# A change to a kernel

A Trainium2 kernel in raw Bass. Each change is traced through the code before it is run; then its result is given, and at the end why.

## The inputs

The reference program's inputs, by name, type and shape:

~~~text
L0_attn_x: float32 [16, 256, 128]
L0_attn_Wq: float32 [128, 128]
L0_attn_bq: float32 [128]
L0_attn_Wk: float32 [128, 128]
L0_attn_bk: float32 [128]
L0_attn_Wv: float32 [128, 128]
L0_attn_bv: float32 [128]
L0_attn_Wo: float32 [128, 128]
L0_attn_bo: float32 [128]
L0_ffn_wqkv: float32 [2, 128, 1536]
L0_ffn_q_scale: float32 [2, 64]
L0_ffn_k_scale: float32 [2, 64]
L0_ffn_wo: float32 [2, 512, 128]
L0_ffn_ln_g: float32 [2, 128]
L0_ffn_ln_b: float32 [2, 128]
L0_ffn_w1: float32 [2, 128, 682]
L0_ffn_b1: float32 [2, 682]
L0_ffn_w2: float32 [2, 341, 128]
L0_ffn_b2: float32 [2, 128]
~~~

## The kernel

This version passes the check below. Parts that the changes do not touch are left out, as marked.

~~~python
from contextlib import ExitStack
import numpy as np
import concourse.bass as bass
from concourse import mybir
F32 = mybir.dt.float32
F32R = mybir.dt.float32r
BF16 = mybir.dt.bfloat16
ALU = mybir.AluOpType
ACT = mybir.ActivationFunctionType
AX = mybir.AxisListType.X
AXY = mybir.AxisListType.XY
P = 128
SEQS, T, C = 16, 256, 128
TILES = T // P
STREAMS = 4
ROUNDS = SEQS // STREAMS
LAYERS = 2
LOCAL_HEADS, LOCAL_D = 8, 64
WINDOW = 64
INNER = LOCAL_HEADS * LOCAL_D
HID = int(C * 4 * 2 / 3)
FULL_HEADS, FULL_D = 16, 8
PAD_D = 32
CHUNKS = INNER // P
HALF = C // 2
HID_ROWS = [min(P, HID - P * n) for n in range((HID + P - 1) // P)]
HC = len(HID_ROWS)
EPS = 1e-5
NORM_FLOOR = 1e-12
MASKED = -1e30
STACKED = (0, 1, 2)
LOW_BLOCK = (1, 2)
FULL_SCALE = float(np.float32(1.0) / np.sqrt(np.float32(FULL_D)))
UNIT = 4
BLOCKS_MAX = 12
# ... lines 36 to 41 stand in the diff
          ("D", "from_full"), ("A", 0), ("D", "mid"), ("A", 1), ("D", "leave")]
LEAVE = 10
EARLY = 1
DENSE_LAYER = {"mid": 0, "to_full": 1, "leave": 1}
QKV_LAYER = {"enter": 0, "mid": 1, "from_full": 0}
def is_full(phase):
    return PHASES[phase][1] == "full"
def heads_of(phase):
    return FULL_HEADS if is_full(phase) else LOCAL_HEADS
def units_of(phase):
    return heads_of(phase) // UNIT
# ... lines 53 to 80 left out
PE, ACTE, DVE, POOL = range(4)
# ... lines 82 to 102 left out
URGENT = {"LNH": -0.35, "NORM": -0.15, "LNT": 14.99, "W1": 4.0, "W2": -16.05, "XADD": -2.72, "WO": 16.68, "WOF":
          53.25, "SPLIT": 4.18, "STATE": 38.05, "LNX": 8.51, "X": 0.04, "N": -0.24, "T": -2.46, "V": 14.39, "VAL":
          4.99, "VALF": 2.43, "R": -5.16, "QF": 18.66}
def passes(step):
    kind, _, ph, n = step
    if kind == "S":
        return [(PE, (0.62 if n % 3 else 0.77) if is_full(ph) else 1.06)]
# ... lines 110 to 118 stand in the diff
    if engine == ACTE:
        return {"X": "Exp", "W1": "Gelu"}.get(kind)
    if engine != PE:
        return None
    if kind == "S":
        return "32x128" if is_full(ph) else "64x64"
    if kind == "V":
        return "128x32" if is_full(ph) else "128x64"
    return "128x128"
def unit_of(step):
    kind, s, ph, n = step
    if kind in ("X", "T"):
        n //= banks_of_unit(ph)
    elif kind == "S":
        n = n // 3 if is_full(ph) else n
    return ("N", s, ph, n)
def banks_scored(step):
    _, s, ph, n = step
    return [("X", s, ph, n)] if is_full(ph) else [("X", s, ph, 2 * n), ("X", s, ph, 2 * n + 1)]
# ... lines 138 to 143 stand in the diff
    first = {}
    at = 0
    for turn in turns:
        first[turn] = at
        at += heads_of(turn[1])
    age, lines = {}, {"S": [], "X": [], "N": [], "T": [], "V": []}
    for s, ph in turns:
        n_units, per = units_of(ph), banks_of_unit(ph)
        counts = {"S": n_units * (per if is_full(ph) else 1), "X": n_units * per, "N": n_units, "T": n_units * per, "V": n_units}
        for kind, n in counts.items():
# ... lines 154 to 157 left out
    for s, ph in dense:
# ... lines 159 to 166 left out
    after = {}
    def wait(step, part, other, other_part=-1, more=0.0):
        after.setdefault((step, part), []).append((other, other_part % len(passes(other)), more))
    w2_before = None
    for start, front, back in parts:
# ... lines 172 to 178 left out
        for n, x in enumerate(front):
            age[x] = start + FRONT_AT + FRONT_SHIFT[x[2]] + SPACING * n
            if n and x[0] != "W1":
                wait(x, 0, front[n - 1])
            elif n:
                wait(x, 0, [y for y in front if y[0] == "LNT"][0])
        for n, x in enumerate(back):
            age[x] = start + BACK_AT + BACK_SHIFT[x[2]] + SPACING * n
            wait(x, 0, front[-1])
            if x[0] == "R":
                wait(x, 0, ("Q",) + x[1:])
        s, ph = front[0][1:3]
        if ph == 0 and s >= STREAMS:
            wait(front[0], 0, ("XADD", s - STREAMS, LEAVE, 0), more=STORING)
        elif ph:
            for u in range(units_of(ph - 1)):
                wait(front[0], 0, ("V", s, ph - 1, u))
        if ("S", s, ph + 1, 0) in age:
            for x in back:
                wait(("S", s, ph + 1, 0), 0, x)
                if x[0] == "VAL":
                    wait(("V", s, ph + 1, 0), 0, x, more=SHIFT)
        gates = [x for x in front if x[0] == "W1"]
        if gates:
            if w2_before is not None:
                wait(gates[0], 0, w2_before, 0)
            w2_before = [x for x in front if x[0] == "W2"][0]
            wait(gates[0], 1, gates[-1], 0)
            for x, y in zip(gates[1:], gates):
                wait(x, 1, y, 1)
    banks = lines["X"]
    for x in lines["S"]:
        for y in banks_scored(x):
            wait(y, 0, x)
            if banks.index(y) >= SCORE_BANKS:
# ... lines 214 to 219 stand in the diff
            before = earlier_unit[unit_of(x)]
# ... lines 221 to 232 stand in the diff
        wait(x, 2, ropes[u])
    for x, before in zip(ropes[SQUARES:], ropes):
        wait(x, 1, before, 2)
    for x, before in zip(lines.get("QF", [])[1:], lines.get("QF", [])):
        wait(x, 1, before, 2)
    waiting = [[] for _ in range(4)]
    for line in lines.values():
        for n, x in enumerate(line):
            for part, (engine, _) in enumerate(passes(x)):
                if part:
                    wait(x, part, x, part - 1)
                elif n:
                    wait(x, 0, line[n - 1], 0)
                waiting[engine].append((age[x] - (URGENT.get(x[0], 0.0) if engine != PE else 0.0), x, part))
# ... lines 247 to 249 left out
def lay_out(waiting, after):
# ... lines 251 to 253 left out
    while any(waiting):
        best = None
        for engine in range(4):
            choice = None
            for entry in waiting[engine][:60]:
                _, x, part = entry
# ... lines 260 to 285 left out
        start, engine, entry, bank = best
        _, x, part = entry
# ... lines 288 to 327 left out
ORDER, PE_ORDER, ACT_ORDER, DVE_ORDER, POOL_ORDER, BANK_OF, DONE_AT = lay_out(*plan(
# ... lines 329 to 331 left out
    BANK_OF[_step] = (_n % (POOL_BANKS - 1), None)
_FILLS = [x for x in PE_FIRST if x[0] in POOLED]
for _n, _step in enumerate(_FILLS[POOL_BANKS - 1:]):
    BANK_OF[_step] = (BANK_OF[_step][0], _FILLS[_n])
def served():
    at = {x: DONE_AT[x, 1] for x in ORDER if x[0] == "VAL"}
    at.update({x: DONE_AT[x, 1] for x in ORDER if x[0] == "XADD" and x[2] == LEAVE})
    at.update({x: DONE_AT[x, 0] for x in ORDER if x[0] == "COPY" and x[1] + STREAMS < SEQS})
    return sorted(at, key=lambda x: at[x])
# ... lines 341 to 350 left out
SCORE_NO = {y: n for n, y in enumerate(y for x in PE_ORDER if x[0] == "S" for y in banks_scored(x))}
SCORED_AT = {n: x for x, n in SCORE_NO.items()}
UNIT_NO = {x: n for n, x in enumerate(x for x in DVE_ORDER if x[0] == "N")}
UNIT_AT = {n: x for x, n in UNIT_NO.items()}
def ropes_before(back):
    out = {}
    for order in (PE_FIRST, PE_ORDER):
        ropes = [x for x in order if x[0] == "Q"]
        out.update(zip(ropes[back:], ropes))
    return out
ROPE_BEFORE = ropes_before(ROPES)
SQUARES_BEFORE = ropes_before(SQUARES)
def high_before():
# ... lines 364 to 369 stand in the diff
def unit_before(step):
    return UNIT_AT.get(UNIT_NO[unit_of(step)] - UNITS_KEPT)
def emits(step):
    kind = step[0]
# ... lines 374 to 382 stand in the diff
        "LNX": {"vector_step": 1, "var_ready": 1, "pool_step": 1, "rstd_ready": 1},
        "NORM": {"normed": 1},
        "LNT": {"high_ready": 1, "split_ready": 1},
        "W1": {"gelu_ready": 1, "hidden_ready": 1},
        "W2": {"state_ready": 1},
        "WOF": {"state_ready": 1},
# ... lines 389 to 394 left out
        "R": {"qk_ready": 1},
        "QF": {"high_parts": 1, "stacked": 1},
    }[kind].copy()
    if kind in DENSE:
        out["bank_filled"] = 1
    return out
RELEASES = {"WO": "state_ready", "NORM": "normed", "LNT": "split_ready", "W1": "hidden_ready",
# ... lines 402 to 414 stand in the diff
    for order, names in zip(orders, COUNTED):
        for step in order:
            for name, n in emits(step).items():
                if name in names and n:
                    total[name] += n
# ... lines 420 to 423 left out
def macaron(nc: bass.Bass, a, out):
    with ExitStack() as ctx:
        def sb(name, shape, dt=F32):
            return ctx.enter_context(nc.sbuf_tensor(name, shape, dt))
        def psum(name):
            return ctx.enter_context(nc.psum_tensor(name, [P, 512], F32))
        def sem(name):
            return ctx.enter_context(nc.semaphore(name))
# ... lines 432 to 436 left out
        wf_lo = sb("wf_lo", [P, 3, FULL_HEADS * PAD_D], F32R)
        wo = sb("wo", [P, LAYERS, CHUNKS, C])
        w2 = sb("w2", [P, LAYERS, HC, C])
        wof = sb("wof", [P, CHUNKS, C])
        lng = sb("lng", [P, LAYERS])
        lnb = sb("lnb", [P, LAYERS])
        b1 = sb("b1", [P, LAYERS, 2 * HC])
# ... lines 444 to 449 stand in the diff
        rope = sb("rope", [P, LAYERS, TILES, 2, 2, LOCAL_D])
# ... lines 451 to 461 stand in the diff
        x_sb = per_stream("x_sb", [P, TILES, C])
        state = per_stream("state", [P, T + 1])
        normal = per_stream("normal", [P, TILES, C])
        y_t = [x[:].rearrange("p t c -> p (t c)") for x in normal]
        bn = per_stream("bn", [P, TILES, 6])
        mean_var = per_stream("mean_var", [P, TILES, 2])
        var_eps = per_stream("var_eps", [P, TILES])
# ... lines 469 to 472 left out
        sums = sb("sums", [P, ROPES, LOCAL_HEADS])
# ... lines 474 to 486 left out
        with ExitStack() as setup:
            def staged(name, shape):
                return setup.enter_context(nc.sbuf_tensor(name, shape, F32))
# ... lines 490 to 499 left out
        o_full = [x[:].rearrange("p t (c q) -> p (t c) q", q=T) for x in between]
# ... lines 501 to 506 left out
        probs = sb("probs", [P, UNITS_KEPT, BLOCKS_MAX, P])
        turned = sb("turned", [P, UNITS_KEPT, BLOCKS_MAX * P])
        ps_scores = [psum(f"ps_scores{n}") for n in range(SCORE_BANKS)]
        ps_pool = [psum(f"ps_pool{n}") for n in range(POOL_BANKS)]
        ps_fold = ps_pool[POOL_BANKS - 1]
        entry_loaded = sem("entry_loaded")
        w_loaded = sem("w_loaded")
        f_loaded = sem("f_loaded")
# ... lines 515 to 523 left out
        sems = {name: sem(name) for name in TOTAL}
        def count(name, step, back=0):
            if step in NTH_FIRST.get(name, {}):
                return NTH_FIRST[name][step] - back
            return START[name] + NTH[name][step] - back
        def later(name, steps):
            return max(count(name, x) for x in steps)
        block = ctx.enter_context(nc.Block())
        x_dram = a["L0_attn_x"].rearrange("s (t p) c -> s p t c", p=P)
# ... lines 533 to 541 stand in the diff
        @block.sync
        def _(sp):
            def load_x(s):
                sp.dma_start(x_in[s][:], x_dram[s]).then_inc(x_loaded[s], 16)
            for s in range(EARLY):
# ... lines 547 to 551 left out
            with nc.allow_non_contiguous_dma(reason="bias columns, once"):
# ... lines 553 to 566 left out
                for l in range(LAYERS):
# ... lines 568 to 571 left out
                    for m in range(2 * HC):
                        at, rows = w1_cols(m)
# ... lines 574 to 580 left out
                for j in range(P // PAD_D):
                    rows = slice(PAD_D * j, PAD_D * j + FULL_D)
                    for b, name in enumerate(("L0_attn_bq", "L0_attn_bk", "L0_attn_bv")):
                        for part in STACKED if b < 2 else (0,):
                            at = PAD_D * j + FULL_D * part
                            order = "(j c d) -> j d c" if b < 2 else "(c j d) -> j d c"
                            sp.dma_start(biasf[at:at + FULL_D, b, :], a[name].rearrange(order, j=4, d=FULL_D)[j]).then_inc(f_loaded, 16)
                            m += 1
                    sp.dma_start(wof[rows], a["L0_attn_Wo"].rearrange("(c j d) n -> j d c n", j=4, d=FULL_D)[j]).then_inc(f_loaded, 16)
                    m += 1
                assert m == N_FLOADS
            def store(s):
                sp.wait_ge(sems["x_ready"], count("x_ready", ("XADD", s, LEAVE, 0)))
                sp.dma_start(out_dram[s], x_sb[s][:]).then_inc(stored[s], 16)
            def shift(step):
                s, t = step[1], step[3]
                sp.wait_ge(sems["values_ready"], count("values_ready", step))
# ... lines 598 to 600 left out
            def load_next(step):
                sp.wait_ge(sems["x_taken"], count("x_taken", step))
# ... lines 603 to 620 left out
        def _(pool):
            nc.gpsimd.memset(neg_half[:], -0.5)
            nc.gpsimd.memset(ident[:], 0.0).then_inc(cleared, 1)
            pool.wait_ge(cleared, 1)
            n = 1
            def select(t, base, step, chan, op, fill):
                nonlocal n
                nc.gpsimd.affine_select(out=t, in_=t, compare_op=op, fill=fill, base=base,
                                        pattern=[[0, n_] for n_ in t.shape[1:-1]] + [[step, t.shape[-1]]],
                                        channel_multiplier=chan).then_inc(cleared, 1)
                n += 1
                pool.wait_ge(cleared, n)
# ... lines 633 to 637 left out
            nc.gpsimd.memset(wof[:], 0.0).then_inc(pads_cleared, 1)
            def norm_scale(step):
                s = step[1]
                pool.wait_ge(sems["var_ready"], count("var_ready", step))
                nc.gpsimd.tensor_scalar(var_eps[s][:], mean_var[s][:, :, 1], EPS, None, ALU.add).then_inc(sems["pool_step"], 1)
                pool.wait_ge(sems["pool_step"], count("pool_step", step))
                nc.gpsimd.tensor_tensor(rstd[s][:], var_eps[s][:], neg_half[:, 0:TILES], ALU.pow).then_inc(sems["rstd_ready"], 1)
            def rope_join(step):
                u = ROPE_NO[step] % ROPES
                pool.wait_ge(sems["rope_parts"], count("rope_parts", step))
# ... lines 648 to 654 left out
                pool.wait_ge(sems["squares_summed"], count("squares_summed", step))
                nc.gpsimd.tensor_scalar(sums_floor[:, u], sums[:, u], NORM_FLOOR * NORM_FLOOR, None,
                                        ALU.max).then_inc(sems["pool_step"], 1)
                pool.wait_ge(sems["pool_step"], count("pool_step", step, 1))
                nc.gpsimd.tensor_tensor(rnorm[:, u], sums_floor[:, u], neg_half[:], ALU.pow).then_inc(sems["pool_step"], 1)
                if step in ROPE_BEFORE:
                    before = ROPE_BEFORE[step]
                    pool.wait_ge(sems["bank_filled"], count("bank_filled", ("R",) + before[1:]))
                pool.wait_ge(sems["pool_step"], count("pool_step", step))
                nc.gpsimd.tensor_tensor(roped[:, u].rearrange("p (h d) -> p h d", d=LOCAL_D),
                                        joined,
                                        rnorm[:, u].rearrange("p (h o) -> p h o", o=1).to_broadcast([P, LOCAL_HEADS, LOCAL_D]),
                                        ALU.mult).then_inc(sems["rope_ready"], 1)
# ... lines 668 to 675 left out
            nc.gpsimd.memset(ident_b[:], 0.0)
            nc.gpsimd.memset(mask_local[:], 0.0)
            nc.gpsimd.memset(mask_full[:], 0.0).then_inc(cleared, 1)
            n += 1
            pool.wait_ge(cleared, n)
            select(ident_b[:], 0, -1, 1, ALU.not_equal, 1.0)
            for rows in (slice(0, HALF), slice(HALF, P)):
# ... lines 683 to 691 stand in the diff
            assert n == N_CLEARED, n
            for step in POOL_FIRST:
                if step[0] == "Q":
                    take(step)
            for step in POOL_ORDER:
                take(step)
        @block.scalar
        def _(act):
            def exp_scores(step):
                _, s, ph, k = step
                u, bank = UNIT_NO[unit_of(step)] % UNITS_KEPT, ps_scores[SCORE_NO[step] % SCORE_BANKS]
                act.wait_ge(sems["max_ready"], count("max_ready", step))
# ... lines 704 to 709 stand in the diff
                    blocks = [(h, h, 1) for h in range(UNIT)]
                else:
                    blocks = [(UNIT + 2 * h, UNIT + h, 2) for h in (2 * (k % 3) - 2, 2 * (k % 3) - 1)]
                at = 0
                for block, row, wide in blocks:
                    last = nc.scalar.activation(probs[:, u, block:block + wide].rearrange("p b j -> p (b j)"),
                                                bank[:, at:at + P * wide], ACT.Exp, bias=neg_max[:, u, row:row + 1],
                                                accum_out=prob_sum[:, u, row:row + 1])
                    at += P * wide
                last.then_inc(sems["probs_ready"], 1)
            def copy_turned(step):
                _, s, ph, k = step
                u, bank = UNIT_NO[unit_of(step)] % UNITS_KEPT, ps_pool[BANK_OF[step][0]]
                act.wait_ge(sems["probs_turned"], count("probs_turned", step))
                before = unit_before(step)
                if before is not None:
                    act.wait_ge(sems["heads_summed"], count("heads_summed", sums_of(before)))
                if is_full(ph):
                    dst = turned[:, u].rearrange("p (h x) -> p h x", h=UNIT)[:, :, P * (k % 3):P * (k % 3 + 1)]
                    src = bank[:].rearrange("p (h x) -> p h x", h=UNIT)
                else:
                    dst, src = turned[:, u, 4 * P * (k % 2):4 * P * (k % 2 + 1)], bank[:]
                nc.scalar.activation(dst, src, ACT.Copy).then_inc(sems["turned_copied"], 1)
            def copy_heads(step):
                s, ph, m = step[1:]
# ... lines 735 to 742 stand in the diff
            def dense(step):
                kind, s, ph, n = step
                bank = ps_pool[BANK_OF[step][0]]
                act.wait_ge(sems["bank_filled"], count("bank_filled", step))
                if kind == "STATE":
                    nc.scalar.activation(state[s][0:HALF, 0:T], bank[0:HALF, 0:T], ACT.Copy)
                    nc.scalar.activation(state[s][HALF:C, 1:T + 1], bank[HALF:C, 0:T], ACT.Copy).then_inc(sems["state_set"], 1)
                if kind == "LNT":
                    nc.scalar.activation(h_hi[s][:], bank[:, 0:T], ACT.Copy).then_inc(sems["high_ready"], 1)
                if kind == "Q":
                    u = ROPE_NO[step]
                    if step in SQUARES_BEFORE:
                        act.wait_ge(sems["squares_summed"], count("squares_summed", SQUARES_BEFORE[step]))
                    nc.scalar.activation(squares[:, u % SQUARES], bank[:], ACT.Square).then_inc(sems["squares_ready"], 1)
                if kind in ("VAL", "VALF"):
                    nc.scalar.activation(val[s][:, n], bank[:], ACT.Copy).then_inc(sems["values_ready"], 1)
                if kind == "R":
                    dst = (q_t if n % 2 == 0 else k_t)[s]
                    nc.scalar.activation(dst[:, :, P * (n // 2):P * (n // 2 + 1)],
                                         bank[:].rearrange("p (c q) -> p c q", c=CHUNKS), ACT.Copy).then_inc(sems["qk_ready"], 1)
                if kind == "QF":
                    if step in STACKED_BEFORE:
                        act.wait_ge(sems["stacked"], count("stacked", STACKED_BEFORE[step]))
                    w = n // 2
                    for m in range(2):
                        c = 2 * (n % 2) + m
                        last = nc.scalar.activation(high[:, m], bank[:, T * m:T * (m + 1)], ACT.Identity,
                                                    bias=low_bias[:, w, c:c + 1], scale=low_rows[:, w:w + 1])
                    last.then_inc(sems["high_parts"], 1)
                if kind == "W1":
                    l, rows = DENSE_LAYER[PHASES[ph][1]], HID_ROWS[n]
                    nc.scalar.activation(gelu[0:rows, n], bank[0:rows, 0:T], ACT.Gelu,
                                         bias=b1f[0:rows, l, HC + n:HC + n + 1]).then_inc(sems["gelu_ready"], 1)
# ... lines 776 to 788 left out
        def _(dve):
# ... lines 790 to 809 left out
            def prepare(part):
# ... lines 811 to 817 left out
                if part == 1:
                    nc.vector.tensor_copy(w1_hi[:], scaled1[:])
                    for m in range(3):
                        for block in STACKED if m < 2 else (0,):
                            for j in range(UNIT):
                                to = padded[:, m, j::UNIT] if m < 2 else padded[:, m, UNIT * j:UNIT * (j + 1)]
                                of = stagef[:, m, UNIT * FULL_D * j:UNIT * FULL_D * (j + 1)]
# ... lines 825 to 836 left out
                                                 wf_hi[:].bitcast(F32), ALU.subtract))
            def prepare_biases():
                dve.wait_ge(fold_summed, 1)
                for l in range(LAYERS):
                    for m in range(2 * HC):
# ... lines 842 to 847 stand in the diff
                    ones = ident[:].rearrange("p (j r) -> p j r", r=PAD_D)[:, :, FULL_D * block:FULL_D * (block + 1)]
                    last = nc.vector.tensor_reduce(low_rows[:, m:m + 1], ones, AXY, ALU.add, negate=True)
                link(last)
                for m in range(2):
                    last = nc.vector.tensor_scalar(low_bias[:, m], biasf[:, m], low_rows[:, m:m + 1], None, ALU.mult)
                last.then_inc(weights_ready, 1)
                dve.wait_ge(weights_ready, 1)
                dve.wait_ge(cleared, N_CLEARED)
            def row_max(step):
                _, s, ph, k = step
                u, bank = UNIT_NO[unit_of(step)] % UNITS_KEPT, ps_scores[SCORE_NO[step] % SCORE_BANKS]
                dve.wait_ge(sems["scores_ready"], count("scores_ready", scores_of(step)))
# ... lines 860 to 864 left out
                else:
                    at = UNIT + 2 * (k % 3 - 1)
                    dst, src = neg_max[:, u, at:at + 2], bank[:].rearrange("p (h j) -> p h j", h=2)
                nc.vector.tensor_reduce(dst, src, AX, ALU.max, negate=True).then_inc(sems["max_ready"], 1)
            def scale_probs(step):
                _, s, ph, n = step
# ... lines 871 to 884 stand in the diff
                    last = nc.vector.bn_stats(bn[s][:, t], source[t])
                last.then_inc(sems["vector_step"], 1)
                dve.wait_ge(sems["vector_step"], count("vector_step", step))
                for t in range(TILES):
                    last = nc.vector.bn_aggr(mean_var[s][:, t], bn[s][:, t])
                last.then_inc(sems["var_ready"], 1)
            def normalise(step, source):
                s = step[1]
                dve.wait_ge(sems["rstd_ready"], count("rstd_ready", last_step({"LNH", "LNX"}, step)))
# ... lines 894 to 896 left out
                last.then_inc(sems["normed"], 1)
            def add_to_state(s, bank, dst, bias):
# ... lines 899 to 906 left out
                last.then_inc(sems["state_ready"], 1)
            def dense(step):
# ... lines 909 to 911 left out
                if kind == "COPY":
# ... lines 913 to 915 left out
                    nc.vector.tensor_copy(x_sb[s][:], x_in[s][:]).then_inc(sems["x_taken"], 1)
                elif kind == "LNX":
                    before = last_step({"XADD", "COPY"}, step)
                    name = "x_taken" if before[0] == "COPY" else "x_ready"
                    dve.wait_ge(sems[name], count(name, before))
                    layer_norm(step, [x_sb[s][:, t] for t in range(TILES)])
                elif kind == "NORM":
                    before = last_step({"LNH", "LNX"}, step)
# ... lines 924 to 928 left out
                elif kind == "SPLIT":
                    if last_step({"STATE", "W2"}, step)[0] == "STATE":
                        dve.wait_ge(sems["state_set"], count("state_set", last_step({"STATE"}, step)))
                    else:
                        dve.wait_ge(sems["state_ready"], count("state_ready", last_step({"W2"}, step)))
                    nc.vector.tensor_copy(h_hi[s][:], state[s][:, 0:T]).then_inc(sems["vector_step"], 1)
                    dve.wait_ge(sems["vector_step"], count("vector_step", step))
                    nc.vector.tensor_tensor(h_lo[s][:], state[s][:, 0:T], h_hi[s][:].bitcast(F32),
                                            ALU.subtract).then_inc(sems["split_ready"], 1)
                elif kind == "LNT":
                    dve.wait_ge(sems["high_ready"], count("high_ready", step))
                    nc.vector.tensor_tensor(h_lo[s][:], bank[:, 0:T], h_hi[s][:].bitcast(F32),
                                            ALU.subtract).then_inc(sems["split_ready"], 1)
                elif kind == "Q":
                    u, t, m = ROPE_NO[step], n // 2, n % 2
                    table = rope[:, QKV_LAYER[what], t]
                    dve.wait_ge(sems["squares_ready"], count("squares_ready", step))
                    if step in ROPE_BEFORE:
                        dve.wait_ge(sems["rope_ready"], count("rope_ready", ROPE_BEFORE[step]))
                    square, u = u % SQUARES, u % ROPES
                    nc.vector.tensor_tensor(parts[:, u].rearrange("p o (h d) -> p o h d", d=LOCAL_D),
# ... lines 950 to 952 left out
                                            ALU.mult).then_inc(sems["rope_parts"], 1)
                    nc.vector.tensor_reduce(sums[:, u], squares[:, square].rearrange("p (h d) -> p h d", d=LOCAL_D), AX,
                                            ALU.add).then_inc(sems["squares_summed"], 1)
                elif kind == "QF":
                    dst, w = (stacked_q, stacked_k)[n // 2], n // 2
                    dve.wait_ge(sems["high_parts"], count("high_parts", step))
# ... lines 959 to 964 left out
                elif kind == "W1":
                    l, rows = DENSE_LAYER[what], HID_ROWS[n]
                    dve.wait_ge(sems["gelu_ready"], count("gelu_ready", step))
                    nc.vector.scalar_tensor_tensor(out=hidden[0:rows, n], in0=bank[0:rows, T:2 * T],
                                                   scalar=b1f[0:rows, l, n:n + 1], in1=gelu[0:rows, n],
                                                   op0=ALU.add, op1=ALU.mult).then_inc(sems["hidden_ready"], 1)
                else:
                    dve.wait_ge(sems["bank_filled"], count("bank_filled", step))
# ... lines 973 to 979 left out
                    if kind == "WOF":
                        nc.vector.tensor_scalar(y_t[s], bank[:, 0:T], bof[:, 0:1], None, ALU.add).then_inc(sems["state_ready"], 1)
                    if kind == "XADD":
                        nc.vector.scalar_tensor_tensor(out=x_sb[s][:].rearrange("p t c -> p (t c)"), in0=bank[:, 0:T],
                                                       scalar=1.0 if what == "from_full" else 0.5,
                                                       in1=x_sb[s][:].rearrange("p t c -> p (t c)"),
                                                       op0=ALU.mult, op1=ALU.add).then_inc(sems["x_ready"], 1)
# ... lines 987 to 999 left out
            for part in range(projections - 1, 4):
                prepare(part)
            prepare_biases()
            for step in DVE_ORDER:
                if step[0] == "X":
# ... lines 1005 to 1010 stand in the diff
        def _(pe):
            def split_matmul(dst, hi, lo, w_hi, w_lo, moving_weights):
                for n, (h, w) in enumerate(((hi, w_hi), (lo, w_hi), (hi, w_lo))):
                    lhs, rhs = (h, w) if moving_weights else (w, h)
                    last = nc.tensor.matmul(dst, lhs, rhs, start=(n == 0), stop=(n == 2))
                return last
            def scores(step):
                _, s, ph, n = step
                if n == 0 and is_full(ph):
                    pe.wait_ge(sems["stacked"], later("stacked", [("QF", s, ph - 1, k) for k in range(4)]))
                elif n == 0:
                    pe.wait_ge(sems["qk_ready"], later("qk_ready", [("R", s, ph - 1, k) for k in range(4)]))
                emptied = [SCORED_AT[SCORE_NO[x] - SCORE_BANKS] for x in banks_scored(step) if SCORE_NO[x] >= SCORE_BANKS]
                if emptied:
                    pe.wait_ge(sems["probs_ready"], later("probs_ready", emptied))
                banks = [ps_scores[SCORE_NO[x] % SCORE_BANKS] for x in banks_scored(step)]
# ... lines 1027 to 1039 stand in the diff
                    for odd, bank in enumerate(banks):
                        rows = slice(HALF * odd, HALF * (odd + 1))
                        nc.tensor.matmul(bank[HALF * half:HALF * (half + 1), :], ident_b[rows, rows],
                                         mask_local[rows, half].rearrange("p (o t) j -> p o t j", o=1).to_broadcast(
                                             [HALF, 2, TILES, P]), start=True, stop=False, skip_group_check=True)
                for c in range(2):
                    for t in range(TILES):
                        for half in range(2):
                            w = 2 * t + half
                            j0 = WINDOW if w == 0 else 0
                            at = P * (TILES * c + t)
                            for odd, bank in enumerate(banks):
                                rows = slice(LOCAL_D * odd, LOCAL_D * (odd + 1))
                                last = nc.tensor.matmul(bank[HALF * half:HALF * (half + 1), at + j0:at + P],
                                                        q_t[s][rows, 2 * n + c, WINDOW * w:WINDOW * (w + 1)],
                                                        k_t[s][rows, 2 * n + c, WINDOW * (w - 1) + j0:WINDOW * (w + 1)],
                                                        start=False, stop=True, skip_group_check=True)
                last.then_inc(sems["scores_ready"], 1)
            def bank_for(step, name=None, needed=None):
                bank, before = BANK_OF[step]
# ... lines 1060 to 1066 stand in the diff
                    pe.wait_ge(sems[emptied], count(emptied, before))
                if name is not None:
                    pe.wait_ge(sems[name], later(name, needed))
                return ps_pool[bank]
            def turn(step):
# ... lines 1072 to 1081 stand in the diff
                last.then_inc(sems["probs_turned"], 1)
            def values(step):
                _, s, ph, m = step
                full = is_full(ph)
                u = UNIT_NO[unit_of(step)] % UNITS_KEPT
                bank = bank_for(step, "turned_copied", turned_for(step))
                if m == 0:
                    pe.wait_ge(sems["values_ready"], later("values_ready", [("VALF" if full else "VAL", s, ph - 1, t) for t in range(TILES)]))
# ... lines 1090 to 1095 stand in the diff
                            last = nc.tensor.matmul(bank[at:at + PAD_D, P * t:T], val[s][:, t, PAD_D * (UNIT * m + h):PAD_D * (UNIT * m + h + 1)],
                                                    turned[:, u, of:of + T - P * t], start=(t == 0), stop=(t == TILES - 1),
                                                    skip_group_check=True)
                else:
                    for w in range(T // WINDOW):
                        of_window = val[s][:, w // 2] if w % 2 else between[s][:, w // 2]
                        for c in range(2):
                            for odd in range(2):
                                at, h = LOCAL_D * odd, UNIT * m + 2 * c + odd
                                q0 = P * (4 * c + 2 * odd + w // 2) + WINDOW * (w % 2)
                                last = nc.tensor.matmul(bank[at:at + LOCAL_D, T * c + WINDOW * w:T * c + WINDOW * (w + 1)],
                                                        of_window[:, LOCAL_D * h:LOCAL_D * (h + 1)],
                                                        turned[:, u, q0:q0 + WINDOW], start=True, stop=True)
                last.then_inc(sems["heads_summed"], 1)
            def dense(step):
                kind, s, ph, n = step
# ... lines 1112 to 1118 stand in the diff
                    name, needed = "normed", [last_step({"NORM"}, step)]
                if kind == "XADD":
                    name, needed = "state_ready", [last_step({"W2", "WOF"}, step)]
                if kind in ("W1", "Q", "VAL", "QF", "VALF"):
                    name, needed = "split_ready", [last_step({"SPLIT", "LNT"}, step)]
                if kind == "W2":
                    name, needed = "hidden_ready", [("W1", s, ph, k) for k in range(HC)]
# ... lines 1126 to 1140 left out
                if kind == "W1":
                    l = DENSE_LAYER[what]
                    for m, at0 in ((HC + n, 0), (n, T)):
                        at, rows = w1_cols(m)
# ... lines 1145 to 1164 left out
                if kind == "R":
                    pe.wait_ge(sems["rope_ready"], count("rope_ready", ("Q",) + step[1:]))
# ... lines 1167 to 1173 left out
                    pe.wait_ge(entry_ready, 1)
                dense(step)
            pe.wait_ge(w_loaded, 16 * N_WLOADS)
            for l in range(LAYERS):
                for m in range(2 * HC):
# ... lines 1179 to 1184 stand in the diff
            for name in ALL_DONE:
                if START[name]:
                    pe.wait_ge(sems[name], START[name])
            for step in PE_ORDER:
                if step[0] == "S":
# ... lines 1190 to 1226 left out
~~~

## The check

Each version is built for the chip and then run in the instruction-level simulator with its race detector on. The run must end, and the outputs must be finite and agree with the reference within bounds. A version can fail by a data race, a semaphore race, a deadlock, NaN or inf, wrong values, a read of memory that it has not written, or a refusal by the build. The simulator fills memory that was never written with NaN and refuses most reads of bytes that still belong to an earlier tile. The race detector takes semaphore waits and drains, with what follows from them, as order. Queue order serves between TensorE's matmuls and transposes, except in the row-tile case below; on another engine it does not order a compute instruction's write after an earlier compute instruction's read, whatever the distance. It also counts as data races, when nothing orders them, two engines on one PSUM bank and 32-partition quadrant, reads included; two matmuls from different row tiles of one tiling mode into one bank and quadrant; and two Pool instructions in which different Q7 cores both read or both write the same 16 partitions, the cores being counted from each operand's start partition. A wait on an engine's compute instruction covers its earlier compute instructions. Most reads of SBUF or PSUM bytes last written under another tensor's name are refused, padding included.

## Change 1, to the kernel above

~~~diff
--- before.py
+++ after.py
@@ -36,6 +36,7 @@
 SCORE_BANKS = 3
 POOL_BANKS = 5
 UNITS_KEPT = 2
+INVERSES = 4
 ROPES = 3
 SQUARES = 2
 PHASES = [("D", "enter"), ("A", 0), ("D", "mid"), ("A", 1), ("D", "to_full"), ("A", "full"),
@@ -110,9 +111,9 @@
     if kind == "X":
         return [(DVE, 0.6), (ACTE, 0.93 if is_full(ph) and n % 3 else 1.4)]
     if kind == "N":
-        return [(DVE, 2.06 if is_full(ph) else 1.48)]
+        return [(DVE, 0.1 if is_full(ph) else 1.48)]
     if kind == "V":
-        return [(PE, 0.65 if is_full(ph) else 0.93), (ACTE, 0.38 if is_full(ph) else 0.5)]
+        return [(PE, 1.0), (ACTE, 0.27), (DVE, 0.4)] if is_full(ph) else [(PE, 0.93), (ACTE, 0.5)]
     return PASSES[kind]
 def setting(step, engine):
     kind, _, ph, _ = step
@@ -138,6 +139,9 @@
 def turned_for(step):
     _, s, ph, m = step
     return [("T", s, ph, banks_of_unit(ph) * m + k) for k in range(banks_of_unit(ph))]
+def exps_turned(step):
+    _, s, ph, k = step
+    return [("X", s, ph, k)] if k % 3 == 0 else [("X", s, ph, k - k % 3 + j) for j in (1, 2)]
 def sums_of(unit):
     return ("V",) + unit[1:]
 def plan(turns, dense):
@@ -214,6 +218,12 @@
                 wait(x, 0, banks[banks.index(y) - SCORE_BANKS])
     units = lines["N"]
     earlier_unit = {x: units[g - UNITS_KEPT] for g, x in enumerate(units) if g >= UNITS_KEPT}
+    for x, before in zip(units[INVERSES:], units):
+        if is_full(before[2]):
+            wait(x, 0, sums_of(before), 0)
+    inverses = [x for x in lines["V"] if is_full(x[2])]
+    for x, before in zip(inverses[1:], inverses):
+        wait(x, 1, before, 2)
     for x in banks:
         wait(unit_of(x), 0, x)
         if unit_of(x) in earlier_unit:
@@ -221,12 +231,18 @@
             for y in turned_for(before):
                 wait(x, 1, y, 0)
     for x in lines["T"]:
-        wait(x, 0, unit_of(x))
+        if is_full(x[2]):
+            for y in exps_turned(x):
+                wait(x, 0, y)
+        else:
+            wait(x, 0, unit_of(x))
         if unit_of(x) in earlier_unit:
             wait(x, 1, sums_of(earlier_unit[unit_of(x)]), 0)
     for x in lines["V"]:
         for y in turned_for(x):
             wait(x, 0, y)
+        if is_full(x[2]):
+            wait(x, 0, ("N",) + x[1:])
     ropes = [x for _, _, back in parts for x in back if x[0] == "Q"]
     for u, x in enumerate(ropes[ROPES:]):
         wait(x, 3, ("R",) + ropes[u][1:], 0)
@@ -364,6 +380,10 @@
     stacks = [x for x in PE_ORDER if x[0] == "QF"]
     return dict(zip(stacks[1:], stacks))
 STACKED_BEFORE = high_before()
+def inverse_before():
+    sums = [x for x in ACT_ORDER if x[0] == "V" and is_full(x[2])]
+    return dict(zip(sums[1:], sums))
+INVERSE_BEFORE = inverse_before()
 def scores_of(step):
     _, s, ph, k = step
     return ("S", s, ph, k if is_full(ph) else k // 2)
@@ -374,9 +394,10 @@
     out = {
         "S": {"scores_ready": 1},
         "X": {"max_ready": 1, "probs_ready": 1},
-        "N": {"vector_step": 1, "probs_scaled": 1},
+        "N": {"inverse_ready": 1} if is_full(step[2]) else {"vector_step": 1, "probs_scaled": 1},
         "T": {"probs_turned": 1, "turned_copied": 1},
-        "V": {"heads_summed": 1, "heads_copied": 1},
+        "V": {"heads_summed": 1, "inverse_copied": 1, "heads_scaled": 1} if is_full(step[2]) else
+        {"heads_summed": 1, "heads_copied": 1},
         "COPY": {"x_taken": 1},
         "WO": {"state_ready": 1},
         "LNH": {"vector_step": 1, "var_ready": 1, "pool_step": 1, "rstd_ready": 1},
@@ -402,13 +423,15 @@
             "W2": "state_ready", "WOF": "state_ready", "XADD": "x_ready", "STATE": "state_set",
             "Q": "rope_parts", "VAL": "values_ready", "VALF": "values_ready", "R": "qk_ready",
             "QF": "stacked", "T": "turned_copied", "V": "heads_copied"}
+def releases(step):
+    return "heads_scaled" if step[0] == "V" and is_full(step[2]) else RELEASES[step[0]]
 COUNTED = (("scores_ready", "probs_turned", "heads_summed", "bank_filled"),
-           ("probs_ready", "turned_copied", "heads_copied", "state_set", "high_ready", "squares_ready",
+           ("probs_ready", "turned_copied", "heads_copied", "inverse_copied", "state_set", "high_ready", "squares_ready",
             "values_ready", "qk_ready", "gelu_ready", "high_parts"),
-           ("max_ready", "vector_step", "probs_scaled", "x_taken", "state_ready", "var_ready", "normed",
+           ("max_ready", "vector_step", "probs_scaled", "inverse_ready", "heads_scaled", "x_taken", "state_ready", "var_ready", "normed",
             "split_ready", "hidden_ready", "x_ready", "squares_summed", "rope_parts", "stacked"),
            ("rstd_ready", "pool_step", "rope_ready"))
-ALL_DONE = ("probs_ready", "turned_copied", "heads_copied", "state_set", "values_ready", "qk_ready", "state_ready",
+ALL_DONE = ("probs_ready", "turned_copied", "heads_copied", "heads_scaled", "state_set", "values_ready", "qk_ready", "state_ready",
             "normed", "split_ready", "hidden_ready", "x_ready", "rope_parts", "stacked")
 def tally(orders):
     total, nth = {name: 0 for names in COUNTED for name in names}, {}
@@ -444,6 +467,7 @@
         b1f = sb("b1f", [P, LAYERS, 2 * HC])
         b2 = sb("b2", [P, LAYERS])
         bof = sb("bof", [P, 1])
+        inverse = sb("inverse", [P, T])
         biasf = sb("biasf", [P, 3, CHUNKS])
         low_rows = sb("low_rows", [P, 2])
         low_bias = sb("low_bias", [P, 2, CHUNKS])
@@ -451,11 +475,11 @@
         ident = sb("ident", [P, P])
         ident_b = sb("ident_b", [P, P], BF16)
         mask_local = sb("mask_local", [P, 2, TILES, P], BF16)
-        mask_full = sb("mask_full", [P, 2, 4, P], BF16)
+        mask_full = sb("mask_full", [P, 1, P], BF16)
         neg_half = sb("neg_half", [P, LOCAL_HEADS])
         neg_max = sb("neg_max", [P, UNITS_KEPT, 8])
         prob_sum = sb("prob_sum", [P, UNITS_KEPT, 8])
-        prob_inv = sb("prob_inv", [P, UNITS_KEPT, 8])
+        prob_inv = sb("prob_inv", [P, INVERSES, 8])
         def per_stream(name, shape, dt=F32, streams=range(STREAMS)):
             return [sb(f"{name}{s}", shape, dt) for s in streams]
         x_in = per_stream("x_in", [P, TILES, C])
@@ -533,9 +557,10 @@
         out_dram = out.rearrange("s (t p) c -> s p t c", p=P)
         N_WLOADS = -1 + 2 * LAYERS + 3 + LAYERS * (3 + 2 * HC) + 4
         N_FLOADS = (2 * len(STACKED) + 2) * P // PAD_D
-        N_CLEARED = 12
+        N_CLEARED = 10
         LOCAL_PHASES = [ph for ph in range(1, LEAVE) if ph % 2 and not is_full(ph)]
         SHIFTS = 3 * 16
+        FOLD_V = 2 * HC * LAYERS
         def w1_cols(n):
             at = P * (n % HC) + (HID if n >= HC else 0)
             return at, HID_ROWS[n % HC]
@@ -683,9 +708,7 @@
                 both = mask_local[rows].rearrange("p o b j -> p (o b) j")
                 select(both, 0, 1, -1, ALU.is_ge, MASKED)
                 select(both, WINDOW, -1, 1, ALU.is_ge, MASKED)
-            select(mask_full[:, 0], 0, -1, 1, ALU.is_ge, MASKED)
-            for block in (1, 3):
-                select(mask_full[:, 1, block], 0, -1, 1, ALU.is_ge, MASKED)
+            select(mask_full[:], 0, -1, 1, ALU.is_ge, MASKED)
             last = nc.gpsimd.memset(mask_local[:, 0, 0, 0:WINDOW], MASKED)
             last.then_inc(cleared, 1)
             n += 1
@@ -704,6 +727,8 @@
                 before = unit_before(step)
                 if before is not None:
                     act.wait_ge(sems["probs_turned"], later("probs_turned", turned_for(before)))
+                    if is_full(before[2]):
+                        act.wait_ge(sems["inverse_ready"], count("inverse_ready", before))
                 if not is_full(ph):
                     blocks = [(4 * c + 2 * (k % 2) + t, 4 * c + 2 * (k % 2) + t, 1) for c in range(2) for t in range(TILES)]
                 elif k % 3 == 0:
@@ -735,8 +760,9 @@
                 bank = ps_pool[BANK_OF[step][0]]
                 act.wait_ge(sems["heads_summed"], count("heads_summed", step))
                 if is_full(ph):
-                    nc.scalar.activation(o_full[s][:, m], bank[:, 0:T], ACT.Identity,
-                                         bias=biasf[:, 2, m:m + 1]).then_inc(sems["heads_copied"], 1)
+                    if step in INVERSE_BEFORE:
+                        act.wait_ge(sems["heads_scaled"], count("heads_scaled", INVERSE_BEFORE[step]))
+                    nc.scalar.activation(inverse[:], bank[:, T:2 * T], ACT.Copy).then_inc(sems["inverse_copied"], 1)
                 else:
                     nc.scalar.activation(o_t[s][:, 2 * m:2 * m + 2], bank[:].rearrange("p (c q) -> p c q", c=2),
                                          ACT.Copy).then_inc(sems["heads_copied"], 1)
@@ -842,6 +868,7 @@
                         rows = w1_cols(m)[1]
                         nc.vector.tensor_tensor(b1f[0:rows, l, m:m + 1], b1[0:rows, l, m:m + 1],
                                                 ps_fold[0:rows, 2 * HC * l + m:2 * HC * l + m + 1], ALU.add)
+                nc.vector.tensor_tensor(bof[:], bof[:], ps_fold[:, FOLD_V:FOLD_V + 1], ALU.add)
                 dve.wait_ge(f_loaded, 16 * N_FLOADS)
                 nc.vector.tensor_scalar(biasf[:, 0], biasf[:, 0], FULL_SCALE, None, ALU.mult)
                 for m, block in enumerate(LOW_BLOCK):
@@ -871,14 +898,23 @@
                 u = UNIT_NO[step] % UNITS_KEPT
                 of_unit = [("X", s, ph, banks_of_unit(ph) * n + k) for k in range(banks_of_unit(ph))]
                 dve.wait_ge(sems["probs_ready"], later("probs_ready", of_unit))
-                nc.vector.reciprocal(prob_inv[:, u], prob_sum[:, u]).then_inc(sems["vector_step"], 1)
+                i = UNIT_NO[step] % INVERSES
+                before = UNIT_AT.get(UNIT_NO[step] - INVERSES)
+                if before is not None and is_full(before[2]):
+                    dve.wait_ge(sems["heads_summed"], count("heads_summed", sums_of(before)))
+                if is_full(ph):
+                    nc.vector.reciprocal(prob_inv[:, i], prob_sum[:, u]).then_inc(sems["inverse_ready"], 1)
+                    return
+                nc.vector.reciprocal(prob_inv[:, i], prob_sum[:, u]).then_inc(sems["vector_step"], 1)
                 dve.wait_ge(sems["vector_step"], count("vector_step", step))
-                groups = [(0, 8, 1, 0)] if not is_full(ph) else [(0, UNIT, 1, 0), (UNIT, UNIT, 2, UNIT)]
-                for block, rows, wide, row in groups:
-                    of = probs[:, u, block:block + rows * wide].rearrange("p (r w) j -> p r (w j)", w=wide)
-                    inv = prob_inv[:, u, row:row + rows].rearrange("p (r o) -> p r o", o=1).to_broadcast([P, rows, P * wide])
-                    last = nc.vector.tensor_tensor(of, of, inv, ALU.mult)
-                last.then_inc(sems["probs_scaled"], 1)
+                nc.vector.tensor_tensor(probs[:, u, 0:8], probs[:, u, 0:8],
+                                        prob_inv[:, i].rearrange("p (r o) -> p r o", o=1).to_broadcast([P, 8, P]),
+                                        ALU.mult).then_inc(sems["probs_scaled"], 1)
+            def scale_heads(step):
+                _, s, ph, m = step
+                bank = ps_pool[BANK_OF[step][0]]
+                dve.wait_ge(sems["inverse_copied"], count("inverse_copied", step))
+                nc.vector.tensor_tensor(o_full[s][:, m], bank[:, 0:T], inverse[:], ALU.mult).then_inc(sems["heads_scaled"], 1)
             def layer_norm(step, source):
                 s = step[1]
                 for t in range(TILES):
@@ -1005,6 +1041,8 @@
                     row_max(step)
                 elif step[0] == "N":
                     scale_probs(step)
+                elif step[0] == "V":
+                    scale_heads(step)
                 else:
                     dense(step)
         @block.tensor
@@ -1027,13 +1065,18 @@
                 if is_full(ph):
                     u, kind = n // 3, n % 3
                     rows, bank = slice(PAD_D * u, PAD_D * (u + 1)), banks[0]
-                    nc.tensor.matmul(bank[:], ident_b[:], mask_full[:, min(kind, 1)].rearrange("p b j -> p (b j)"),
-                                     start=True, stop=False, skip_group_check=True)
+                    if kind == 0:
+                        nc.tensor.matmul(bank[:], ident_b[:], mask_full[:].to_broadcast([P, UNIT, P]), start=True, stop=False,
+                                         skip_group_check=True)
                     for at, h in enumerate(range(UNIT) if kind == 0 else (2 * kind - 2, 2 * kind - 1)):
                         keys = T if kind else P
                         q = stacked_q[s][rows, h, P:T] if kind else stacked_q[s][rows, h, 0:P]
                         last = nc.tensor.matmul(bank[:, keys * at:keys * (at + 1)], q, stacked_k[s][rows, h, 0:keys],
-                                                start=False, stop=True, skip_group_check=True)
+                                                start=kind > 0, stop=kind == 0, skip_group_check=True)
+                    if kind:
+                        last = nc.tensor.matmul(bank[:].rearrange("p (h j) -> p h j", h=2)[:, :, P:T], ident_b[:],
+                                                mask_full[:].to_broadcast([P, 2, P]), start=False, stop=True,
+                                                skip_group_check=True)
                     last.then_inc(sems["scores_ready"], 1)
                     return
                 for half in range(2):
@@ -1060,7 +1103,7 @@
                 if before is not None:
                     if before[0] == "LNH":
                         before = ("NORM",) + before[1:]
-                    emptied = RELEASES[before[0]]
+                    emptied = releases(before)
                     if emptied == name:
                         pe.wait_ge(sems[name], later(name, [before] + needed))
                         return ps_pool[bank]
@@ -1072,10 +1115,11 @@
                 _, s, ph, k = step
                 u = UNIT_NO[unit_of(step)] % UNITS_KEPT
                 bank = bank_for(step)
-                pe.wait_ge(sems["probs_scaled"], count("probs_scaled", unit_of(step)))
                 if is_full(ph):
+                    pe.wait_ge(sems["probs_ready"], later("probs_ready", exps_turned(step)))
                     blocks = [h if k % 3 == 0 else UNIT + 2 * h + k % 3 - 1 for h in range(UNIT)]
                 else:
+                    pe.wait_ge(sems["probs_scaled"], count("probs_scaled", unit_of(step)))
                     blocks = [4 * (k % 2) + n for n in range(4)]
                 for n, block in enumerate(blocks):
                     last = nc.tensor.transpose(bank[:, P * n:P * (n + 1)], probs[:, u, block], ident[:])
@@ -1090,6 +1134,14 @@
                     if not full:
                         pe.wait_ge(shifted[s], SHIFTS * (s // STREAMS * len(LOCAL_PHASES) + LOCAL_PHASES.index(ph) + 1))
                 if full:
+                    i = UNIT_NO[unit_of(step)] % INVERSES
+                    pe.wait_ge(sems["inverse_ready"], count("inverse_ready", ("N",) + step[1:]))
+                    for t in range(TILES):
+                        for h in range(UNIT):
+                            at, row = PAD_D * h, UNIT * t + h
+                            nc.tensor.matmul(bank[at:at + PAD_D, T + P * t:T + P * (t + 1)],
+                                             prob_inv[:, i, row:row + 1].to_broadcast([P, PAD_D]), ident[:],
+                                             start=True, stop=True)
                     for t in range(TILES):
                         for h in range(UNIT):
                             at, of = PAD_D * h, 3 * P * h + T * t
@@ -1112,7 +1164,8 @@
                 what = PHASES[ph][1]
                 name, needed = None, None
                 if kind in ("WO", "WOF"):
-                    name, needed = "heads_copied", [("V", s, ph - 1, k) for k in range(units_of(ph - 1))]
+                    name = "heads_copied" if kind == "WO" else "heads_scaled"
+                    needed = [("V", s, ph - 1, k) for k in range(units_of(ph - 1))]
                 if kind == "LNH":
                     name, needed = "state_ready", [last_step({"WO"}, step)]
                 if kind in ("LNT", "STATE"):
@@ -1179,6 +1232,10 @@
                     at, rows = w1_cols(m)
                     last = nc.tensor.matmul(ps_fold[0:rows, 2 * HC * l + m:2 * HC * l + m + 1], stage1[:, l, at:at + rows],
                                             lnb[:, l:l + 1], start=True, stop=True)
+            pe.wait_ge(f_loaded, 16 * N_FLOADS)
+            for c in range(CHUNKS):
+                last = nc.tensor.matmul(ps_fold[:, FOLD_V:FOLD_V + 1], wof[:, c], biasf[:, 2, c:c + 1],
+                                        start=(c == 0), stop=(c == CHUNKS - 1))
             last.then_inc(fold_summed, 1)
             pe.wait_ge(weights_ready, 1)
             pe.wait_ge(cleared, N_CLEARED)
~~~

### Trace

1. Hunks, in order.
 - `INVERSES = 4`. `passes`: full "N" costs 0.1; full "V" gains a DVE part.
 - `exps_turned`, new waits in `plan`, `inverse_before`.
 - `emits`, `releases`, `COUNTED`, `ALL_DONE`: new `inverse_ready`, `inverse_copied`, `heads_scaled`.
 - SBUF: `inverse` [128,256] is added, `mask_full` shrinks to [128,1,128], `prob_inv` gets 4 slots.
 - `N_CLEARED` 12 to 10, `FOLD_V`, one mask select in place of three.
 - ACT: `exp_scores` waits on `inverse_ready`; full heads copy bank columns 256:512 to `inverse`.
 - DVE: `bof` add from `ps_fold`, reciprocal only for full units, `scale_heads`.
 - PE: full scores reordered (mask last when `kind` > 0), `turn` waits on `probs_ready`, inverse matmuls in `values`, WOF waits on `heads_scaled`, value-bias fold.

2. Counts. The removed selects are one for `mask_full[:, 0]` and two for blocks 1 and 3; one remains, so 12-2 = 10 matches `N_CLEARED`. `select` on a [128,1,128] view builds pattern `[[0,1],[-1,128]]`, legal. HC = 3 because HID = 341, so `FOLD_V` = 2*3*2 = 12, a free column of the 512 in `ps_fold`. SBUF growth is 1 KiB for `inverse` plus 64 bytes for `prob_inv`, less 1792 bytes from `mask_full`: a net shrink.

3. Fold. Is `bof` or `biasf` read before loading? PE waits `w_loaded` and then `pe.wait_ge(f_loaded, 16 * N_FLOADS)`, and increments `fold_summed` on the last fold matmul; DVE starts with `dve.wait_ge(fold_summed, 1)`. The four fold matmuls accumulate with only c = 0 starting, and earlier columns keep their data when bits are cleared. The later WOF read of `bof` follows `dve.wait_ge(weights_ready, 1)`. Since the normalised rows sum to 1, adding Wo^T times the value bias to `bof` is the same mathematics. The zeroing of `biasf` padding is in left-out lines.

4. Probabilities to `turn`. T with k%3 == 0 reads blocks 0 to 3, written by X with k%3 == 0 alone. T with k%3 == 1 reads blocks 4, 6, 8, 10; X k%3 == 1 writes 4 to 7 and X k%3 == 2 writes 8 to 11. `exps_turned` names both, and `later("probs_ready", ...)` takes the larger count. Reuse of the slot is held by `probs_turned` of the unit two back. `prob_sum` reuse, formerly covered through `probs_scaled`, now has `act.wait_ge(sems["inverse_ready"], ...)`. Closed.

5. `prob_inv` slots. Unit 4 takes slot 0 again; if unit 0 was full, DVE waits `heads_summed` of its V, after PE's last read. If unit 0 was local, the reader was DVE's own scaling; its `probs_scaled` led to `probs_turned`, which unit 2's exps awaited before `probs_ready`, which DVE awaited at unit 2's N. Ordered.

6. `values`, full branch. For t = 0, 1 and h = 0..3 the matmul writes partitions 32h to 32h+31, columns 256+128t to 383+128t. The stationary operand is one `prob_inv` column repeated 32 times and the moving one is `ident`, so each row holds 1/sum by query. Does the values' `start=(t == 0)` spoil it? It clears bits, not data, and nothing accumulates on columns 256:512 afterwards. In quadrant h the t = 0 value matmul covers 0:256 and t = 1 adds on 128:256, with no start between them in that quadrant. Sound.

7. `inverse` and `heads_scaled`. ACT reads 256:512 after `heads_summed`; DVE reads 0:256 after `inverse_copied`, so two engines do not meet in the bank. ACT rewrites `inverse` only after `heads_scaled` of the earlier V. `scale_heads` has one PSUM input and one SBUF input, both legal. The bank is released through `releases`, which gives `heads_scaled`, and WOF waits on the same name. Closed.

8. Full scores, `kind` = 0. Mask matmul with `start=True` writes all of columns 0:512, setting every bit. Four q·k matmuls with `start=False` add at 0, 128, 256, 384. Right.

9. Full scores, `kind` = 1, unit u = 0: `enumerate` gives (at 0, h 0) and (at 1, h 1), keys = 256. Both carry `start=kind > 0`, which is True.
 - at 0: `bank[:, 0:256]`, clears the bank's bits, overwrites, sets bits of 0:256.
 - at 1: `bank[:, 256:512]`, again started. Which bits does it clear? The Trainium skill's PSUM page states that a `first_mm` matmul clears bits over the whole 2 KiB bank on the quadrants written. The output is 128 partitions, so all four quadrants: bits of 0:256 become clear, with data kept; bits of 256:512 are set.
 - mask: `start=False` onto the `[:, :, P:T]` view, that is columns 128:256 and 384:512.
 Does it add in both places? At 384:512 the bit is set, so it adds. At 128:256 the bit is clear, so it overwrites: the q·k scores of the first head become 0 on or below the diagonal and -1e30 above it.

10. Could anything reopen those bits or stop the run? Between at 1 and the mask matmul no other PE instruction is issued, and the same page says that such a second start gives no error but loses the first group's partial sum. `skip_group_check=True` on all three removes the check of groups. The row tiles differ in mode (32-row against 128-row), with queue order between TensorE instructions, so no race is added. The former code avoided this with one start over the whole bank.

11. Consequence. `kind` = 2 repeats it for at 0, so heads 0 and 2 of every full unit lose the scores of keys 128 to 255 for queries 128 to 255. `row_max` reads the changed bank, including zeros, so exponents and sums remain finite and the row sum is positive. The softmax weights are then wrong for half the heads on the second query tile, and this passes through `scale_heads`, WOF and the later phases into `out`. It happens on every schedule, since it depends only on PE's program order.

12. Weighing. The orders checked in steps 3 to 7 close, and the operands there are legal. The certain fault is the pair of started matmuls sharing one bank before the mask, which turns an addition into an overwrite. Parts of the planner are left out, leaving a little doubt about a deadlock, and small scores could soften the error. The forecast is a run that ends, with finite outputs that differ from the reference.

Verdict before the run: it gives wrong values (chance of passing: 7 in 100).

### Result

The version passed the check.

## Why change 1 passed

A near version failed with a data race:

~~~text
RaceCondition: Single-core race (core 0)
READ(prob_inv) without proper synchronization with prior op WRITE(prob_inv) which is DVE instruction #541, but this READ is only synchronized with DVE instructions through #537.
Prior Instruction I-11400 : DVE Reciprocal wait:S[probs_ready]>=82 out=[dt.float32@prob_inv_set:[[16, 128], [1, 8]]] in=[dt.float32@prob_sum_set:[[16, 128], [1, 8]]]  update:S[vector_step]++1
[cut]
~~~

From that version to this one:

~~~diff
--- before.py
+++ after.py
@@ -37,4 +37,5 @@
 POOL_BANKS = 5
 UNITS_KEPT = 2
+INVERSES = 4
 ROPES = 3
 SQUARES = 2
@@ -218,4 +219,10 @@
     units = lines["N"]
     earlier_unit = {x: units[g - UNITS_KEPT] for g, x in enumerate(units) if g >= UNITS_KEPT}
+    for x, before in zip(units[INVERSES:], units):
+        if is_full(before[2]):
+            wait(x, 0, sums_of(before), 0)
+    inverses = [x for x in lines["V"] if is_full(x[2])]
+    for x, before in zip(inverses[1:], inverses):
+        wait(x, 1, before, 2)
     for x in banks:
         wait(unit_of(x), 0, x)
@@ -473,5 +480,5 @@
         neg_max = sb("neg_max", [P, UNITS_KEPT, 8])
         prob_sum = sb("prob_sum", [P, UNITS_KEPT, 8])
-        prob_inv = sb("prob_inv", [P, UNITS_KEPT, 8])
+        prob_inv = sb("prob_inv", [P, INVERSES, 8])
         def per_stream(name, shape, dt=F32, streams=range(STREAMS)):
             return [sb(f"{name}{s}", shape, dt) for s in streams]
@@ -892,14 +899,15 @@
                 of_unit = [("X", s, ph, banks_of_unit(ph) * n + k) for k in range(banks_of_unit(ph))]
                 dve.wait_ge(sems["probs_ready"], later("probs_ready", of_unit))
+                i = UNIT_NO[step] % INVERSES
+                before = UNIT_AT.get(UNIT_NO[step] - INVERSES)
+                if before is not None and is_full(before[2]):
+                    dve.wait_ge(sems["heads_summed"], count("heads_summed", sums_of(before)))
                 if is_full(ph):
-                    before = unit_before(step)
-                    if before is not None and is_full(before[2]):
-                        dve.wait_ge(sems["heads_summed"], count("heads_summed", sums_of(before)))
-                    nc.vector.reciprocal(prob_inv[:, u], prob_sum[:, u]).then_inc(sems["inverse_ready"], 1)
+                    nc.vector.reciprocal(prob_inv[:, i], prob_sum[:, u]).then_inc(sems["inverse_ready"], 1)
                     return
-                nc.vector.reciprocal(prob_inv[:, u], prob_sum[:, u]).then_inc(sems["vector_step"], 1)
+                nc.vector.reciprocal(prob_inv[:, i], prob_sum[:, u]).then_inc(sems["vector_step"], 1)
                 dve.wait_ge(sems["vector_step"], count("vector_step", step))
                 nc.vector.tensor_tensor(probs[:, u, 0:8], probs[:, u, 0:8],
-                                        prob_inv[:, u].rearrange("p (r o) -> p r o", o=1).to_broadcast([P, 8, P]),
+                                        prob_inv[:, i].rearrange("p (r o) -> p r o", o=1).to_broadcast([P, 8, P]),
                                         ALU.mult).then_inc(sems["probs_scaled"], 1)
             def scale_heads(step):
@@ -1127,4 +1135,5 @@
                         pe.wait_ge(shifted[s], SHIFTS * (s // STREAMS * len(LOCAL_PHASES) + LOCAL_PHASES.index(ph) + 1))
                 if full:
+                    i = UNIT_NO[unit_of(step)] % INVERSES
                     pe.wait_ge(sems["inverse_ready"], count("inverse_ready", ("N",) + step[1:]))
                     for t in range(TILES):
@@ -1132,5 +1141,6 @@
                             at, row = PAD_D * h, UNIT * t + h
                             nc.tensor.matmul(bank[at:at + PAD_D, T + P * t:T + P * (t + 1)],
-                                                prob_inv[:, u, row:row + 1].to_broadcast([P, PAD_D]), ident[:], start=True, stop=True)
+                                             prob_inv[:, i, row:row + 1].to_broadcast([P, PAD_D]), ident[:],
+                                             start=True, stop=True)
                     for t in range(TILES):
                         for h in range(UNIT):
~~~

The message locates one break: a reuse of a `prob_inv` slot. In the near version slots alternated over `UNITS_KEPT` = 2, and DVE waited for `heads_summed` of the earlier full unit only inside `if is_full(ph)`. A local unit after a full one therefore wrote its slot with no such wait. The message fits: the writer is a DVE Reciprocal that updates `vector_step`, which only the local branch does, and its partition step of 16 is two slots of 8. The reader is not named; likely it is the PE matmul on `prob_inv[:, u, row:row + 1]`, whose `inverse_ready` wait covers an earlier DVE instruction.

This version waits in either kind of phase: `if before is not None and is_full(before[2]):` now precedes the branch. `heads_summed` rides on V's last matmul, so the reads are over by then. Four slots and the planner edge over `units[INVERSES:]` delay the reuse; no run of the wait without them is shown. The rule is the check's: a write after another engine's read needs a wait.

The masked scores also passed. For `kind` > 0 two starts share a bank before an adding mask. By the Trainium skill's PSUM page the second start clears the first head's bits, so the mask overwrites. The pass disagrees with that reading, or the bounds hide the error; no run separates these. A chip run is not shown.

The trace in hindsight. Steps 9 to 11 led to the wrong forecast. Step 9 quoted `start=kind > 0` and applied the page's bank-wide clear. That is a fair reading for the chip, but steps 11 and 12 carried it over to the simulator as certain and to an error above the bounds, checking neither. The check does not say over what region the simulator clears the written-bits, and the scores' size was never estimated. The printed code does show two starts followed by a mask with `start=False`; it supports doubt, not a certain failure of the check. Whether this version has that fault on a chip remains open: the page says yes, and the pass settles nothing there.

Step 5 was right about the slot reuse: it followed both a full and a local earlier unit, and the near message bears out the full case. It did not remark that the wait stands outside the `is_full(ph)` branch, which is what keeps the local writer safe. The recount of the other numbers, including `FOLD_V` = 12 and the 1792 bytes, holds.

To carry over. When a buffer's reader moves to another engine for one kind of unit, check that every later writer of its slot, of either kind, waits for that reader. A chip rule on PSUM bits that a page states should be weighed apart from what the simulator will report.
